# A change to a kernel

A Trainium2 kernel in raw Bass. Each change is traced through the code before it is run; then its result is given, and at the end why.

## The inputs

From the reference program:

~~~python
kernel_name = 'mk_flamingo_gated_d1_seqx_r4_48e99e'
~~~

The reference program's inputs, by name, type and shape:

~~~text
x: float32 [4, 1024, 256]
ctx_1024: float32 [4, 77, 256]
_lenS2: int32 [4]
g_xattn: float32 [1]
g_ffn: float32 [1]
L0_xattn_W: float32 [256, 256]
L0_xattn_b: float32 [256]
L0_ffn_router_w: float32 [8, 256]
L0_ffn_w_gate: float32 [8, 512, 256]
L0_ffn_w_up: float32 [8, 512, 256]
L0_ffn_w_down: float32 [8, 256, 512]
~~~

## The kernel

This version passes the check below. Parts that the changes do not touch are left out, as marked.

~~~python
import concourse.bass as bass
from concourse import mybir
from contextlib import ExitStack
F32 = mybir.dt.float32
F32R = mybir.dt.float32r
F16 = mybir.dt.float16
BF16 = mybir.dt.bfloat16
I32 = mybir.dt.int32
U32 = mybir.dt.uint32
ALU = mybir.AluOpType
ACT = mybir.ActivationFunctionType
AX = mybir.AxisListType
P = 128
BATCH, SEQ, D = 4, 1024, 256
CTX = 77
NE, HID, TOPK = 8, 512, 2
N = BATCH * SEQ
DC, HC = D // P, HID // P
G = 4
GROUPS = N // (G * P)
NT = N // P
QT = SEQ // P
KR = 96
# ... lines 24 to 44 stand in the diff
def moe_flamingo(nc, x, xT, ctx_rows, ctxT, lens, g_x, g_f, w_rows, wT, b_row, b_col, router, weights, out):
    xn_rows = nc.dram_tensor("xn_rows", (N + P, ROW), F32, kind="Internal").ap()
    es = ExitStack()
    with es:
        def sb(name, shape, dt=F32, stack=es):
            return stack.enter_context(nc.sbuf_tensor(name, shape, dt))
        def pb(name, shape, stack):
            return stack.enter_context(nc.psum_tensor(name, shape, F32))
        def sem(name):
# ... lines 54 to 95 stand in the diff
        ones_row = sb("ones_row", [1, CTX], F32, a)
        kst = sb("kst", [KR, BATCH, 6], F32, a)
        kmv = sb("kmv", [KR, BATCH, 2], F32, a)
        lens_i = sb("lens_i", [G, BATCH], I32, a)
        lens_f = sb("lens_f", [G, BATCH], F32, a)
        graw = sb("graw", [P, 2], F32, a)
        kpos = sb("kpos", [G, G, KR], F32, a)
        tri = sb("tri", [P, P], BF16, a)
# ... lines 104 to 110 stand in the diff
        ssq = sb("ssq", [P, 2, G], F32, a)
        mv = sb("mv", [P, G, 2], F32, a)
        mx = sb("mx", [P, 2, G], F32, a)
# ... lines 114 to 146 left out
        high = sb("high", [P, UNITS], I32, a)
        starts = sb("starts", [P, UNITS, NE], F32, a)
        first = sb("first", [P, UNITS], F32, a)
        col = sb("col", [P, UNITS], F32, a)
        sign = sb("sign", [P, TILES], F32, a)
# ... lines 152 to 184 stand in the diff
        lens_loaded = sem("lens_loaded")
        gates_loaded = sem("gates_loaded")
        values_loaded = sem("values_loaded")
        pool_consts = sem("pool_consts")
# ... lines 189 to 196 left out
        wr_copied = sem("wr_copied")
        vw_ready = sem("vw_ready")
# ... lines 199 to 206 stand in the diff
        negmean_ready = sem("negmean_ready")
        ssq_ready = sem("ssq_ready")
# ... lines 209 to 231 left out
        tile_hot = sem("tile_hot")
        list_ready = sem("list_ready")
# ... lines 234 to 253 stand in the diff
        xT_loaded = [sem(f"xT_loaded{i}") for i in range(2)]
# ... lines 255 to 275 stand in the diff
        def _(sp):
            x_v = x.rearrange("(n p) d -> p n d", p=P)
            out_v = out[0:N, :].rearrange("(n p) d -> p n d", p=P)
            xn_v = xn_rows[0:N, :].rearrange("(n p) d -> p n d", p=P)
            xT_v = xT.rearrange("(c p) n -> p c n", p=P)
            def load_x(g):
                sp.dma_start(xg[:, slot_of(g):slot_of(g) + G], x_v[:, g * G:(g + 1) * G, :]
# ... lines 283 to 291 stand in the diff
            sp.wait_ge(kr_zeroed, 1)
            sp.dma_start(kr[0:CTX, :, :], ctx_rows.rearrange("b k d -> k b d")).then_inc(keys_loaded, 16)
            sp.dma_start(kr[CTX:CTX + NE, :, :], router.unsqueeze(1).to_broadcast([NE, BATCH, D])
# ... lines 295 to 299 left out
            sp.wait_ge(scores_ready, 1)
            load_xT(2)
            load_x(2)
            sp.wait_ge(ssq_ready, 1)
            load_x(3)
            for k in range(GROUPS):
                if k + 3 < GROUPS:
                    sp.wait_ge(scores_ready, k + 2)
                    load_xT(k + 3)
                sp.wait_ge(attn_used, k + 1)
                sp.dma_start(out_v[:, k * G:(k + 1) * G, :], xg[:, slot_of(k):slot_of(k) + G]
                             ).then_inc(x2_stored[k % 2], 16)
                if k > 0:
                    store_xn(k - 1)
                if k + 4 < GROUPS:
                    if k > 0:
# ... lines 316 to 343 stand in the diff
            gp = nc.gpsimd
            exact = dict(allow_small_or_imprecise_dtypes=True)
            gp.memset(ones[:], 1.0).then_inc(ones_ready, 1)
# ... lines 347 to 349 left out
            gp.memset(one8[:], 1.0).then_inc(pool_consts, 1)
            pool.wait_ge(pool_consts, 1)
            gp.affine_select(out=ident[:], in_=ident[:], pattern=[[-1, P]], compare_op=ALU.is_equal,
                             fill=0.0, base=0, channel_multiplier=1).then_inc(pool_consts, 1)
# ... lines 354 to 357 left out
            gp.affine_select(out=kpos[:], in_=kpos[:], pattern=[[-1, G], [0, KR]], compare_op=ALU.is_equal,
                             fill=-1.0, base=0, channel_multiplier=1).then_inc(mask_steps, 1)
            pool.wait_ge(lens_loaded, 16)
            gp.tensor_copy(lens_f[:], lens_i[:]).then_inc(pool_consts, 1)
            pool.wait_ge(pool_consts, 3)
            pool.wait_ge(mask_steps, 2)
            for b in range(BATCH):
                gp.tensor_scalar(krow[:, b], kpos[:].rearrange("p t k -> p (t k)"), lens_f[:, b:b + 1], MASKED,
                                 ALU.is_ge, ALU.mult)
                gp.tensor_scalar(qrow[:, b], qpos[:], lens_f[:, b:b + 1], None, ALU.is_ge).then_inc(masks_ready, 1)
            gp.memset(tri[:], 1.0)
            gp.memset(carry[:, 0], 0.0)
            gp.memset(pad_tile[:], 0.0).then_inc(pool_consts, 1)
            pool.wait_ge(pool_consts, 4)
            gp.affine_select(out=tri[:], in_=tri[:], pattern=[[1, P]], compare_op=ALU.is_gt,
                             fill=0.0, base=0, channel_multiplier=-1)
            gp.iota(code[:, 0:NT // 2], [[P, NT // 2]], base=1, channel_multiplier=1, **exact)
            gp.iota(code[:, NT // 2:NT], [[-P, NT // 2]], base=-1, channel_multiplier=-1, **exact)
# ... lines 376 to 384 stand in the diff
            done = [0]
            def step(ins):
                done[0] += 1
                ins.then_inc(pool_steps, 1)
                pool.wait_ge(pool_steps, done[0])
# ... lines 390 to 399 left out
            def normed_rows(k):
                q = k % 2
                pool.wait_ge(bias2_ready, k + 1)
                if k >= 2:
                    pool.wait_ge(xn_stored[q], 16 * (k // 2))
# ... lines 405 to 407 left out
            def routed(k):
                q = k % 2
                pool.wait_ge(chosen, k + 1)
                gp.tensor_tensor(picks[:, k], oh[:, k, 0], oh[:, k, 1], ALU.add).then_inc(picks_ready, 1)
                pool.wait_ge(gap_exp_ready, k + 1)
                gp.tensor_scalar(ed1[:], ed[:, q], 1.0, None, ALU.add).then_inc(gap_sum_ready, 1)
# ... lines 414 to 418 left out
                gp.tensor_tensor(carry[:, k + 1], carry[:, k], npicks[:], ALU.add).then_inc(carry_ready, 1)
            def weighed(k):
# ... lines 421 to 426 left out
                gp.tensor_tensor(pay[:, q, :, CW:ROW], cw[:, 0], cw[:, 1], ALU.add).then_inc(rows_ready, 1)
            scaled_exp(0)
            scaled_exp(1)
            for k in range(GROUPS):
                if k + 2 < GROUPS:
                    scaled_exp(k + 2)
                routed(k)
# ... lines 434 to 449 stand in the diff
                pool.wait_ge(x2_stored[r], 16 * GROUPS // 2)
            pool.wait_ge(y_added, Y_ADDED0)
# ... lines 452 to 462 stand in the diff
                act.dma_start(dst, src).then_inc(done, 16)
            load(lens_i[:], lens.to_broadcast([G, BATCH]), lens_loaded)
# ... lines 465 to 481 left out
            nc.scalar.copy(wT_sb[:, :, D:OW], ET[:, 0:DC * NE].rearrange("p (c k) -> p c k", c=DC)).then_inc(wr_copied, 1)
# ... lines 483 to 502 left out
            def copy_expT(g):
                act.wait_ge(expT_ready, g + 1)
                nc.scalar.copy(eT[:], ET[0:CTX, :]).then_inc(expT_copied, 1)
            def exp_gap(k):
                act.wait_ge(gap_ready, k + 1)
                nc.scalar.activation(ed[:, k % 2], dl[:], ACT.Exp, scale=float(D) ** 0.5).then_inc(gap_exp_ready, 1)
# ... lines 509 to 513 left out
            for b in range(BATCH):
                act.wait_ge(vw_ready, b + 1)
                nc.scalar.copy(vw[:, b], O[0:CTX, b, 0:OW]).then_inc(vw_copied, 1)
# ... lines 517 to 520 left out
            for k in range(GROUPS):
# ... lines 522 to 524 left out
                exp_gap(k)
                if k + 3 < GROUPS:
# ... lines 527 to 592 stand in the diff
            tt, ts, stt = v.tensor_tensor, v.tensor_scalar, v.scalar_tensor_tensor
            both = [P, TOPK, G, NE]
# ... lines 595 to 609 left out
            for b in range(BATCH):
                ts(kr[:, b], kr[:, b], kmv[:, b, 0:1], None, ALU.subtract).then_inc(keys_centred, 1)
            dve.wait_ge(pool_consts, 5)
            steps = [0]
            def mark(ins):
                steps[0] += 1
                ins.then_inc(dve_steps, 1)
                return steps[0]
            def after(step):
                dve.wait_ge(dve_steps, step)
            def by_tile(g):
                return S[:, g % 2, 0:G * KR].rearrange("p (t k) -> p t k", t=G)
            def negated_means(g):
                dve.wait_ge(scores_ready, g + 1)
                ts(negmean[:, g % 2], by_tile(g)[:, :, CTX + NE], -1.0 / D, None, ALU.mult).then_inc(negmean_ready, 1)
# ... lines 625 to 647 left out
            def own_ranks(k):
                dve.wait_ge(ranks_ready, k + 1)
                at = k % 2 * RANKS
# ... lines 651 to 685 left out
            for k in range(GROUPS):
# ... lines 687 to 689 left out
                at = slot_of(k)
# ... lines 691 to 725 left out
                stt(out=nmr2[:, q], in0=mv[:, :, 0], scalar=-1.0, in1=rstd2[:, q],
                    op0=ALU.mult, op1=ALU.mult).then_inc(bias2_ready, 1)
                after(largest)
                tt(out=dl[:], in0=m8[:, :, 1], in1=m8[:, :, 0], op=ALU.subtract).then_inc(gap_ready, 1)
# ... lines 730 to 735 left out
                tt(out=oh[:, k], in0=iota_e[:].unsqueeze(1).unsqueeze(1).to_broadcast(both),
                   in1=mi[:, :, 0:TOPK].rearrange("p t e -> p e t").unsqueeze(3).to_broadcast(both),
                   op=ALU.is_equal).then_inc(chosen, 1)
# ... lines 739 to 754 left out
            dve.wait_ge(chosen, GROUPS)
            ranked = unit_ranks(last_group, own_ranks(last_group))
# ... lines 757 to 767 stand in the diff
            after(begun)
            after(mark(tt(out=starts[:], in0=oh[:].rearrange("p g c t e -> p (g c t) e"),
                          in1=start[:].unsqueeze(1).to_broadcast([P, UNITS, NE]), op=ALU.mult)))
# ... lines 771 to 792 stand in the diff
            empty = mark(ts(none[:], listed, 0.0, pad_row[:], ALU.is_equal, ALU.mult))
            after(upper)
            sized = mark(stt(out=size[:], in0=sign[:], scalar=1.0, in1=listed, op0=ALU.add, op1=ALU.mult))
            after(empty)
            shifted = mark(stt(out=shift[:], in0=sign[:], scalar=-float(N // 4), in1=none[:], op0=ALU.mult, op1=ALU.add))
# ... lines 798 to 852 stand in the diff
            def keep_busy(bank, count):
                cols = bank.shape[-1] // P
# ... lines 855 to 858 left out
            pe.wait_ge(pool_consts, 2)
# ... lines 860 to 865 left out
            pe.wait_ge(krT_copied, BATCH)
            def scores(g):
# ... lines 868 to 872 left out
                at = g * G * P % SEQ // G
# ... lines 874 to 892 left out
            for b in range(BATCH):
# ... lines 894 to 896 left out
                mm(O[0:CTX, b, 0:OW], ones_row[:], brow[:], start=False, stop=True).then_inc(vw_ready, 1)
# ... lines 898 to 908 left out
            def ranks(k):
                pe.wait_ge(picks_ready, k + 1)
                at = k % 2 * RANKS
# ... lines 912 to 916 left out
                mm(to, tri[:], picks[:, k], start=False, stop=True).then_inc(ranks_ready, 1)
            transpose_exp(0)
            pe.wait_ge(vw_copied, BATCH)
# ... lines 920 to 933 left out
                    transpose_exp(k + 2)
            pe.wait_ge(carry_ready, GROUPS)
# ... lines 936 to 1014 stand in the diff
    import concourse.bacc as bacc
    from concourse.bass_utils import run_bass_kernel_spmd
# ... lines 1017 to 1023 left out
    gate, up, down = (by_chunk(np.asarray(w).transpose(0, 2, 1)) for w in (L0_ffn_w_gate, L0_ffn_w_up, L0_ffn_w_down))
    weights = np.concatenate([np.stack([gate, up], axis=3).reshape(NE, P, HALVES, DOWN),
# ... lines 1026 to 1040 left out
    args.append(nc.dram_tensor("out_rows", (N + P, D), F32, kind="ExternalOutput").ap())
# ... lines 1042 to 1044 left out
~~~

## The check

Each version is built for the chip and then run in the instruction-level simulator with its race detector on. The run must end, and the outputs must be finite and agree with the reference within bounds. A version can fail by a data race, a semaphore race, a deadlock, NaN or inf, wrong values, a read of memory that it has not written, or a refusal by the build. The simulator fills memory that was never written with NaN and refuses most reads of bytes that still belong to an earlier tile.

## Change 1, to the kernel above

~~~diff
--- before.py
+++ after.py
@@ -24,21 +24,21 @@
 OW = D + NE
 EPS = 1e-5
 MASKED = -float(2 ** 100)
-TILES = (TOPK * N - NE) // P + NE
-TW = TILES + 1
+PT = 2 * P
+PAIRS = (TOPK * N - NE) // PT + NE
+LEAST = TOPK * N // PT
+TILES = 2 * PAIRS
 UNITS = TOPK * NT
 CU = TOPK * G
+CHUNK = 2 * CU
 ROW = D + NE
 CW = D
-XR = 8
-AHEAD = 6
-TURNS = (TILES - 2) // XR
-HALF_CODE = N // 2
+XR = 4
+AHEAD = 3
 DOWN = 2 * HID
 HALVES, HW = DC, DOWN + HC // DC * D
-CUTS = 4
-PIECE = HALVES * HW // CUTS
-EARLY, LATE = 3, 3
+HALF = HID // 2
+DW = HC // DC * D
 XS = 5
 RANKS = G * NE
 COUNTS, LIST = 2 * RANKS, P
@@ -54,42 +54,24 @@
             return es.enter_context(nc.semaphore(name))
         ident = sb("ident", [P, P])
         gates = sb("gates", [P, 2])
-        tile_expert = sb("tile_expert", [1, TILES], I32)
-        skewed = sb("skewed", [1, 1], I32)
-        tiles_used = sb("tiles_used", [1, 1], I32)
+        pair_expert = sb("pair_expert", [1, PAIRS], I32)
+        pairs_used = sb("pairs_used", [1, 1], I32)
         pad_tile = sb("pad_tile", [P, ROW])
         idx = sb("idx", [P, TILES], I32)
-        lo = ExitStack()
-        raw = [sb(f"raw{h}", [P, NE, HW], F32, lo) for h in range(HALVES)]
-        lo.close()
-        first_half = ExitStack()
-        sb("raw0_before", [P, (NE - LATE) * HW], F32, first_half)
-        qrow = sb("qrow", [G, BATCH, SEQ // G], BF16, first_half)
-        qpos = sb("qpos", [G, SEQ // G], F16, first_half)
-        krow = sb("krow", [G, BATCH, G * KR], BF16, first_half)
-        squares = sb("squares", [P, G, D], F32, first_half)
-        brow = sb("brow", [1, OW], F32, first_half)
-        first_half.close()
-        second_half = ExitStack()
-        sb("raw1_before", [P, (2 * NE - LATE) * HW], F32, second_half)
-        xTg = sb("xTg", [P, 2, DC, G * P], F32, second_half)
-        ex = sb("ex", [P, 2, G, CTX], F32, second_half)
-        exn = sb("exn", [P, 2, G, CTX], F32, second_half)
-        ctxT_sb = sb("ctxT_sb", [P, DC, BATCH * CTX], F32, second_half)
-        wT_sb = sb("wT_sb", [P, DC, OW], F32, second_half)
-        second_half.close()
-        w_low = [sb(f"w_low{h}", [P, NE * HW], F32R) for h in range(HALVES)]
-        li = ExitStack()
-        sb("first_experts", [P, EARLY * HW], F32, li)
-        at_low = sb("at_low", [P, UNITS, P], F16, li)
-        at_tile = sb("at_tile", [P, UNITS, TW], F16, li)
-        li.close()
-        w_high0 = sb("w_high0", [P, NE * HW], F32R)
+        raw = sb("raw", [P, NE, HALVES * HW])
         a = ExitStack()
+        xTg = sb("xTg", [P, 2, DC, G * P], F32, a)
+        ex = sb("ex", [P, 2, G, CTX], F32, a)
+        exn = sb("exn", [P, 2, G, CTX], F32, a)
+        ctxT_sb = sb("ctxT_sb", [P, DC, BATCH * CTX], F32, a)
+        wT_sb = sb("wT_sb", [P, DC, OW], F32, a)
+        qrow = sb("qrow", [G, BATCH, SEQ // G], BF16, a)
+        qpos = sb("qpos", [G, SEQ // G], F16, a)
+        krow = sb("krow", [G, BATCH, G * KR], BF16, a)
+        squares = sb("squares", [P, G, D], F32, a)
+        brow = sb("brow", [1, OW], F32, a)
         kr = sb("kr", [KR, BATCH, D], F32, a)
         w_sb = sb("w_sb", [P, DC, D], F32, a)
-        xg = sb("xg", [P, XS * G, D], F32, a)
-        pay = sb("pay", [P, 2, G, ROW], F32, a)
         vw = sb("vw", [CTX, BATCH, OW], F32, a)
         krT = sb("krT", [P, BATCH, DC, KR], F32, a)
         bcol = sb("bcol", [P, DC], F32, a)
@@ -104,7 +86,7 @@
         ones = sb("ones", [P, P], BF16, a)
         iota_e = sb("iota_e", [P, NE], F32, a)
         iota_p = sb("iota_p", [P, P], F16, a)
-        iota_t = sb("iota_t", [P, TW], F16, a)
+        iota_t = sb("iota_t", [P, TILES], F16, a)
         code = sb("code", [P, NT], F32, a)
         pad_row = sb("pad_row", [P, 1], F32, a)
         negmean = sb("negmean", [P, 2, G], F32, a)
@@ -152,33 +134,34 @@
         size = sb("size", [P, TILES], F32, a)
         none = sb("none", [P, TILES], F32, a)
         shift = sb("shift", [P, TILES], F32, a)
-        need = sb("need", [1, NE], F32, a)
-        skew_f = sb("skew_f", [1, 1], F32, a)
-        soon = sb("soon", [1, NE], F32, a)
-        J = sb("J", [1, TILES], F32, a)
+        J = sb("J", [1, PAIRS], F32, a)
         nti = sb("nti", [P, NE], I32, a)
         nts = sb("nts", [P, NE], I32, a)
         ntf = sb("ntf", [P, NE], F32, a)
         cum = sb("cum", [P, NE], F32, a)
         start = sb("start", [P, NE], F32, a)
         one8 = sb("one8", [P, NE], F32, a)
-        past = sb("past", [1, TILES, NE], F32, a)
-        tex = sb("tex", [1, TILES], F32, a)
+        past = sb("past", [1, PAIRS, NE], F32, a)
+        tex = sb("tex", [1, PAIRS], F32, a)
+        xg = sb("xg", [P, XS * G, D], F32, a)
+        pay = sb("pay", [P, 2, G, ROW], F32, a)
+        at_low = sb("at_low", [P, UNITS, P], F16, a)
+        at_tile = sb("at_tile", [P, UNITS, TILES], F16, a)
         S = pb("S", [P, 2, 512], a)
         ET = pb("ET", [P, 512], a)
         L = pb("L", [P, 512], a)
         O = pb("O", [P, G, 512], a)
         a.close()
-        w_high = [w_high0, sb("w_high1", [P, NE * HW], F32R)]
-        xt = sb("xt", [P, XR, ROW])
-        xtT = sb("xtT", [P, 2, 2, D], F32R)
-        hid = sb("hid", [P, HID])
-        hT = sb("hT", [P, 2, HID], F32R)
+        xt = sb("xt", [P, 2 * XR, ROW])
+        xtT = sb("xtT", [P, 2, 2, DC, PT], F32R)
+        gu = sb("gu", [P, 2, 2, DC, 2, HALF], F32R)
+        dn = sb("dn", [P, 2, 2, DC, DW], F32R)
+        hid = sb("hid", [P, 2, 2, PT])
+        hT = sb("hT", [P, 2, HC, PT], F32R)
         y = sb("y", [P, 2, D])
-        XT = pb("XT", [P, 2, 512], es)
-        GT = pb("GT", [P, 512], es)
-        UP = pb("UP", [P, 512], es)
-        HT = pb("HT", [P, 512], es)
+        XT = pb("XT", [P, DC, PT], es)
+        GT = pb("GT", [P, 2, 512], es)
+        UP = pb("UP", [P, 2, 512], es)
         Y = pb("Y", [P, 2, 512], es)
         kr_zeroed = sem("kr_zeroed")
         keys_loaded = sem("keys_loaded")
@@ -199,8 +182,6 @@
         vw_copied = sem("vw_copied")
         gates_ready = sem("gates_ready")
         raw_loaded = sem("raw_loaded")
-        raw_next = sem("raw_next")
-        raw_late = sem("raw_late")
         dve_steps = sem("dve_steps")
         pool_steps = sem("pool_steps")
         scores_ready = sem("scores_ready")
@@ -234,20 +215,22 @@
         idx_ready = sem("idx_ready")
         tables_ready = sem("tables_ready")
         pads_stored = sem("pads_stored")
-        tileT_ready = sem("tileT_ready")
-        tile_high = sem("tile_high")
-        tile_low = sem("tile_low")
+        xT_ready = sem("xT_ready")
+        x_high = sem("x_high")
+        x_low = sem("x_low")
+        gu_high = [sem(f"gu_high{q}") for q in range(2)]
+        gu_low = [sem(f"gu_low{q}") for q in range(2)]
+        dn_high = sem("dn_high")
+        dn_low = sem("dn_low")
         gate_ready = sem("gate_ready")
         silu_ready = sem("silu_ready")
         up_ready = sem("up_ready")
-        hidden_ready = sem("hidden_ready")
-        hiddenT_ready = sem("hiddenT_ready")
-        hidden_high = sem("hidden_high")
-        hidden_low = sem("hidden_low")
+        hid_ready = sem("hid_ready")
+        hid_high = sem("hid_high")
+        hid_low = sem("hid_low")
         down_ready = sem("down_ready")
         y_ready = sem("y_ready")
         y_added = sem("y_added")
-        weight_high = sem("weight_high")
         passed_sp = sem("passed_sp")
         passed_act = sem("passed_act")
         x_loaded = [sem(f"x_loaded{i}") for i in range(3)]
@@ -255,21 +238,29 @@
         x2_stored = [sem(f"x2_stored{i}") for i in range(2)]
         xn_stored = [sem(f"xn_stored{i}") for i in range(2)]
         tile_loaded = [sem(f"tile_loaded{i}") for i in range(XR)]
-        RAW_LATE0 = 16 * HALVES * 2
+        SILU0 = HID0 = LOW0 = DOWN0 = Y_READY0 = 2
         Y_ADDED0 = 16 * 2
         KEYS, GATES, VALUES = 16 * 2, 16 * 2, 16 * 5
         def slot_of(g):
             return g % XS * G
         def rows(g, t):
             return xg[:, slot_of(g) + t]
-        def last_tiles(eng, tile):
-            used = eng.value_load(tiles_used[:], min_val=TOPK * N // P, max_val=TILES)
-            def rest(j):
-                if j < TILES:
+        def gate_up_of(e, q):
+            return raw[:, bass.ds(e, 1), :].rearrange("p e (h n) -> p (e h) n", h=HALVES)[:, :, 0:DOWN].rearrange(
+                "p h (w n) -> p h w n", w=2)[:, :, :, q * HALF:(q + 1) * HALF]
+        def down_of(e):
+            return raw[:, bass.ds(e, 1), :].rearrange("p e (h n) -> p (e h) n", h=HALVES)[:, :, DOWN:HW]
+        def each_pair(eng, turn):
+            with eng.Fori(0, LEAST // XR) as i:
+                carried = None
+                for s in range(XR):
+                    carried = turn(XR * i + s, s, i, carried)
+            used = eng.value_load(pairs_used[:], min_val=LEAST, max_val=PAIRS)
+            def rest(j, carried):
+                if j < PAIRS:
                     with eng.If(used > j):
-                        tile(j)
-                        rest(j + 1)
-            rest(TURNS * XR)
+                        rest(j + 1, turn(j, j % XR, j // XR, carried, PAIRS - 1 - j))
+            rest(LEAST, None)
             return used
         block = es.enter_context(nc.Block())
         @block.sync
@@ -283,9 +274,10 @@
                              ).then_inc(x_loaded[g % 3], 16)
             def load_xT(g):
                 sp.dma_start(xTg[:, g % 2], xT_v[:, :, g * G * P:(g + 1) * G * P]).then_inc(xT_loaded[g % 2], 16)
-            def load_weights(e, done):
-                for h in range(HALVES):
-                    sp.dma_start(raw[h][:, e, :], weights[e, :, h]).then_inc(done, 16)
+            def load_weights(e):
+                if e > 0:
+                    sp.wait_ge(raw_loaded, 16 * e)
+                sp.dma_start(raw[:, e], weights[e].rearrange("p h n -> p (h n)")).then_inc(raw_loaded, 16)
             def store_xn(g):
                 sp.wait_ge(rows_ready, g + 1)
                 sp.dma_start(xn_v[:, g * G:(g + 1) * G, :], pay[:, g % 2]).then_inc(xn_stored[g % 2], 16)
@@ -316,28 +308,21 @@
                         sp.wait_ge(x2_stored[(k - 1) % 2], 16 * ((k - 1) // 2 + 1))
                     sp.wait_ge(ssq_ready, k + 2)
                     load_x(k + 4)
-                if k >= GROUPS - EARLY:
-                    load_weights(k - (GROUPS - EARLY), raw_loaded if k == GROUPS - EARLY else raw_next)
+                if GROUPS // 2 <= k < GROUPS - 1:
+                    load_weights(k - GROUPS // 2)
             store_xn(GROUPS - 1)
-            sp.sem_inc(raw_late, RAW_LATE0)
-            load_weights(EARLY, raw_late)
-            load_weights(EARLY + 1, raw_late)
+            for e in range(GROUPS // 2 - 1, NE):
+                load_weights(e)
+            sp.sem_inc(silu_ready, SILU0)
+            sp.sem_inc(hid_ready, HID0)
+            sp.sem_inc(hid_low, LOW0)
+            sp.sem_inc(down_ready, DOWN0)
+            sp.sem_inc(y_ready, Y_READY0)
             sp.wait_ge(tables_ready, 1)
-            is_skewed = sp.value_load(skewed[:], min_val=0, max_val=1)
-            with sp.If(is_skewed == 1):
-                for e in range(EARLY + 2, NE):
-                    load_weights(e, raw_late)
-            sp.wait_ge(y_added, 16 * (XR + 1) + Y_ADDED0)
-            with sp.If(is_skewed == 0):
-                load_weights(EARLY + 2, raw_late)
-                load_weights(EARLY + 3, raw_late)
-            sp.wait_ge(y_added, 16 * (2 * XR + 1) + Y_ADDED0)
-            with sp.If(is_skewed == 0):
-                load_weights(EARLY + 4, raw_late)
             for s in range(XR):
-                sp.wait_ge(tile_loaded[s], 16 * ((TILES - 1 - s) // XR + 1))
-            used = sp.value_load(tiles_used[:], min_val=TOPK * N // P, max_val=TILES)
-            sp.wait_ge(y_added, 16 * used + Y_ADDED0)
+                sp.wait_ge(tile_loaded[s], 32 * ((PAIRS - 1 - s) // XR + 1))
+            used = sp.value_load(pairs_used[:], min_val=LEAST, max_val=PAIRS)
+            sp.wait_ge(y_added, 32 * used + Y_ADDED0)
             sp.sem_inc(passed_sp)
         @block.gpsimd
         def _(pool):
@@ -376,9 +361,8 @@
             gp.iota(pad_row[:], [[1, 1]], base=N + 1, channel_multiplier=1, **exact)
             gp.iota(iota_e[:], [[1, NE]], base=0, channel_multiplier=0, **exact)
             gp.iota(iota_p[:], [[1, P]], base=0, channel_multiplier=0, **exact)
-            gp.iota(iota_t[:], [[1, TW]], base=0, channel_multiplier=0, **exact)
-            gp.iota(J[:], [[1, TILES]], base=0, channel_multiplier=0, **exact)
-            gp.iota(need[:], [[CUTS, NE]], base=2, channel_multiplier=0, **exact).then_inc(pool_consts, 1)
+            gp.iota(iota_t[:], [[1, TILES]], base=0, channel_multiplier=0, **exact)
+            gp.iota(J[:], [[2, PAIRS]], base=0, channel_multiplier=0, **exact).then_inc(pool_consts, 1)
             gp.dma_start(xn_rows[N:N + P, :], pad_tile[:]).then_inc(pads_stored, 16)
             gp.dma_start(out[N:N + P, :], pad_tile[:, 0:D]).then_inc(y_added, Y_ADDED0)
             pool.wait_ge(gates_ready, 1)
@@ -434,16 +418,20 @@
                 normed_rows(k)
                 weighed(k)
             def gather(j):
+                s = j % XR
                 if j >= XR:
-                    pool.wait_ge(y_ready, j - XR + 1)
-                gp.indirect_dma_start(out=xt[:, j % XR, :], out_offset=None, in_=xn_rows,
-                                      in_offset=bass.IndirectOffsetOnAxis(ap=idx[:, j:j + 1], axis=0)
-                                      ).then_inc(tile_loaded[j % XR], 16)
+                    pool.wait_ge(y_ready, 2 * (j - XR) + 2 + Y_READY0)
+                for t in range(2):
+                    gp.indirect_dma_start(out=xt[:, 2 * s + t, :], out_offset=None, in_=xn_rows,
+                                          in_offset=bass.IndirectOffsetOnAxis(ap=idx[:, 2 * j + t:2 * j + t + 1], axis=0)
+                                          ).then_inc(tile_loaded[s], 16)
             def add(j):
-                pool.wait_ge(y_ready, j + 1)
-                pool.wait_ge(y_added, 16 * j + Y_ADDED0)
-                gp.indirect_dma_start(out=out, out_offset=bass.IndirectOffsetOnAxis(ap=idx[:, j:j + 1], axis=0),
-                                      in_=y[:, j % 2, :], in_offset=None, compute_op=ALU.add).then_inc(y_added, 16)
+                pool.wait_ge(y_added, 32 * j + Y_ADDED0)
+                for t in range(2):
+                    pool.wait_ge(y_ready, 2 * j + t + 1 + Y_READY0)
+                    gp.indirect_dma_start(
+                        out=out, out_offset=bass.IndirectOffsetOnAxis(ap=idx[:, 2 * j + t:2 * j + t + 1], axis=0),
+                        in_=y[:, t, :], in_offset=None, compute_op=ALU.add).then_inc(y_added, 16)
             pool.wait_ge(pads_stored, 16)
             for r in range(2):
                 pool.wait_ge(xn_stored[r], 16 * GROUPS // 2)
@@ -452,11 +440,18 @@
             pool.wait_ge(idx_ready, 1)
             for j in range(AHEAD):
                 gather(j)
-            for j in range(TURNS * XR):
+            for j in range(LEAST):
                 add(j)
                 gather(j + AHEAD)
-            gather(TILES - 1)
-            last_tiles(pool, add)
+            for j in range(LEAST + AHEAD, PAIRS):
+                gather(j)
+            used = pool.value_load(pairs_used[:], min_val=LEAST, max_val=PAIRS)
+            def rest(j):
+                if j < PAIRS:
+                    with pool.If(used > j):
+                        add(j)
+                        rest(j + 1)
+            rest(LEAST)
         @block.scalar
         def _(act):
             def load(dst, src, done):
@@ -527,66 +522,59 @@
                     sum_squares(k + 3)
                 if k + 2 < GROUPS:
                     copy_expT(k + 2)
-            def cut_high(e, h, at, size):
-                return nc.scalar.copy(w_high[h][:, bass.ds(e * HW + at, size)],
-                                      raw[h][:, bass.ds(e, 1), at:at + size].rearrange("p e n -> p (e n)"))
-            def cut_all_high(e):
-                for h in range(HALVES):
-                    last = cut_high(e, h, 0, HW)
-                last.then_inc(weight_high, 1)
-            act.wait_ge(raw_loaded, 16 * HALVES)
-            cut_all_high(0)
-            act.wait_ge(raw_next, 16 * HALVES * (EARLY - 1))
-            def tile_highs(j, s):
-                act.wait_ge(tileT_ready, j + 1)
-                nc.scalar.copy(xtT[:, s % 2, 0], XT[:, s % 2, 0:D]).then_inc(tile_high, 1)
-            def silu(j, s):
-                act.wait_ge(gate_ready, j + 1)
-                nc.scalar.activation(hid[:], GT[:], ACT.Silu).then_inc(silu_ready, 1)
-            def hidden_highs(j):
-                act.wait_ge(hiddenT_ready, j + 1)
-                nc.scalar.copy(hT[:, 0], HT[:]).then_inc(hidden_high, 1)
+            def weights_of(j):
+                return act.value_load(pair_expert[0:1, bass.ds(j, 1)], min_val=0, max_val=NE - 1)
+            def cut_gate_up(j, e, q):
+                act.wait_ge(up_ready, 2 * j + q - 1)
+                nc.scalar.copy(gu[:, 0, q], gate_up_of(e, q)).then_inc(gu_high[q], 1)
+            def cut_down(j, e, b):
+                act.wait_ge(down_ready, 2 * j - 2 + DOWN0)
+                nc.scalar.copy(dn[:, 0, b], down_of(e)).then_inc(dn_high, 1)
+            def tile_highs(j, b):
+                act.wait_ge(xT_ready, j + 1)
+                nc.scalar.copy(xtT[:, b, 0], XT[:]).then_inc(x_high, 1)
+            def silu(j, q):
+                act.wait_ge(gate_ready, 2 * j + q + 1)
+                act.wait_ge(hid_low, 2 * j + q - 1 + LOW0)
+                nc.scalar.activation(hid[:, q].rearrange("p h t -> p (h t)"), GT[:, q], ACT.Silu).then_inc(silu_ready, 1)
+            def hid_highs(j, q):
+                act.wait_ge(hid_ready, 2 * j + q + 1 + HID0)
+                nc.scalar.copy(hT[:, 0, 2 * q:2 * q + 2], hid[:, q]).then_inc(hid_high, 1)
             def weigh(j, s, e):
-                act.wait_ge(down_ready, j + 1)
-                act.wait_ge(y_added, 16 * (j - 1) + Y_ADDED0)
-                nc.scalar.mul(y[:, s % 2], Y[:, s % 2, 0:D], xt[:, s, bass.ds(e + CW, 1)]).then_inc(y_ready, 1)
+                act.wait_ge(y_added, 32 * j + Y_ADDED0)
+                for t in range(2):
+                    act.wait_ge(down_ready, 2 * j + t + 1 + DOWN0)
+                    nc.scalar.mul(y[:, t], Y[:, t, 0:D], xt[:, 2 * s + t, bass.ds(e + CW, 1)]).then_inc(y_ready, 1)
             act.wait_ge(tables_ready, 1)
-            is_skewed = act.value_load(skewed[:], min_val=0, max_val=1)
-            with act.If(is_skewed == 1):
-                act.wait_ge(raw_late, 16 * HALVES * (NE - EARLY) + RAW_LATE0)
-                act.wait_ge(idx_ready, 1)
-                for r in range(2):
-                    act.wait_ge(xn_stored[r], 16 * GROUPS // 2)
-                    act.wait_ge(x2_stored[r], 16 * GROUPS // 2)
-                for e in range(1, NE):
-                    cut_all_high(e)
+            e = act.value_load(pair_expert[0:1, 0:1], min_val=0, max_val=NE - 1)
+            act.wait_ge(raw_loaded, 16 * e + 16)
+            act.sem_inc(passed_act)
+            for q in range(2):
+                nc.scalar.copy(gu[:, 0, q], gate_up_of(e, q)).then_inc(gu_high[q], 1)
+            nc.scalar.copy(dn[:, 0, 0], down_of(e)).then_inc(dn_high, 1)
             tile_highs(0, 0)
             tile_highs(1, 1)
             silu(0, 0)
-            def turn(j, s, after=2, piece_of=None):
-                hidden_highs(j)
-                e = act.value_load(tile_expert[0:1, bass.ds(j, 1)], min_val=0, max_val=NE - 1)
-                if after > 0:
-                    silu(j + 1, s + 1)
-                if after > 1:
-                    tile_highs(j + 2, s + 2)
-                if piece_of is not None:
-                    with act.If(is_skewed == 0):
-                        at = s % CUTS * PIECE
-                        cut_high(piece_of, at // HW, at % HW, PIECE).then_inc(weight_high, 1)
+            def turn(j, s, i, e=None, behind=2):
+                if e is None:
+                    e = weights_of(j)
+                e1 = None
+                if behind > 0:
+                    e1 = weights_of(j + 1)
+                    act.wait_ge(raw_loaded, 16 * e1 + 16)
+                    cut_gate_up(j + 1, e1, 0)
+                hid_highs(j, 0)
+                silu(j, 1)
+                if behind > 1:
+                    tile_highs(j + 2, s % 2)
+                hid_highs(j, 1)
+                if behind > 0:
+                    silu(j + 1, 0)
+                    cut_gate_up(j + 1, e1, 1)
+                    cut_down(j + 1, e1, (s + 1) % 2)
                 weigh(j, s, e)
-            with act.Fori(0, NE // 2 - 1) as i:
-                act.wait_ge(raw_late, 16 * HALVES * 2 * i + RAW_LATE0)
-                act.sem_inc(passed_act)
-                for s in range(XR):
-                    turn(XR * i + s, s, piece_of=2 * i + 1 + s // CUTS)
-            act.wait_ge(raw_late, 16 * HALVES * (NE - EARLY) + RAW_LATE0)
-            for s in range(XR):
-                turn(XR * (NE // 2 - 1) + s, s, piece_of=NE - 1 if s < CUTS else None)
-            with act.Fori(NE // 2, TURNS) as i:
-                for s in range(XR):
-                    turn(XR * i + s, s)
-            last_tiles(act, lambda j: turn(j, j % XR, TILES - 1 - j))
+                return e1
+            each_pair(act, turn)
         @block.vector
         def _(dve):
             v = nc.vector
@@ -757,11 +745,11 @@
             placed = low_places(last_group, low_bits(last_group, ranked))
             high_bits = mark(v.tensor_single_scalar(high[:], rank[:], P.bit_length() - 1, ALU.logical_shift_right))
             dve.wait_ge(counts_ready, 1)
-            counted = mark(ts(nti[:], L[:, COUNTS:COUNTS + NE], float(P - 1), None, ALU.add))
+            counted = mark(ts(nti[:], L[:, COUNTS:COUNTS + NE], float(PT - 1), None, ALU.add))
             after(placed)
             at_lows(last_group)
             after(counted)
-            after(mark(v.tensor_single_scalar(nts[:], nti[:], P.bit_length() - 1, ALU.logical_shift_right)))
+            after(mark(ts(nts[:], nti[:], PT.bit_length() - 1, 1, ALU.logical_shift_right, ALU.logical_shift_left)))
             after(mark(v.tensor_copy(ntf[:], nts[:])))
             after(mark(v.tensor_tensor_scan(cum[:], one8[:], ntf[:], 0.0, ALU.mult, ALU.add)))
             begun = mark(tt(out=start[:], in0=cum[:], in1=ntf[:], op=ALU.subtract))
@@ -771,22 +759,10 @@
             after(mark(v.tensor_reduce(first[:], starts[:], axis=AX.X, op=ALU.add)))
             after(high_bits)
             after(mark(tt(out=col[:], in0=first[:], in1=high[:], op=ALU.add)))
-            for u in range(UNITS):
-                last = ts(at_tile[:, u], iota_t[:], col[:, u:u + 1], None, ALU.is_equal)
-                if u % CU == CU - 1:
-                    last.then_inc(tile_hot, 1)
-            passed = mark(tt(out=past[:], in0=J[:].unsqueeze(2).to_broadcast([1, TILES, NE]),
-                             in1=cum[0:1, :].unsqueeze(1).to_broadcast([1, TILES, NE]), op=ALU.is_ge))
-            early = mark(tt(out=soon[:], in0=start[0:1, :], in1=need[:], op=ALU.is_lt))
-            after(passed)
-            owner = mark(v.tensor_reduce(tex[:], past[:], axis=AX.X, op=ALU.add))
-            after(early)
-            any_early = mark(v.tensor_reduce(skew_f[:], soon[0:1, 1:NE], axis=AX.X, op=ALU.max))
-            v.tensor_copy(tiles_used[:], cum[0:1, NE - 1:NE])
-            after(owner)
-            ts(tile_expert[:], tex[:], float(NE - 1), None, ALU.min)
-            after(any_early)
-            v.tensor_copy(skewed[:], skew_f[:]).then_inc(tables_ready, 1)
+            for c in range(0, UNITS, CHUNK):
+                tt(out=at_tile[:, c:c + CHUNK], in0=iota_t[:].unsqueeze(1).to_broadcast([P, CHUNK, TILES]),
+                   in1=col[:, c:c + CHUNK].unsqueeze(2).to_broadcast([P, CHUNK, TILES]),
+                   op=ALU.is_equal).then_inc(tile_hot, 1)
             dve.wait_ge(list_ready, 1)
             listed = L[:, LIST:LIST + TILES]
             upper = mark(ts(sign[:], listed, 0.0, -2.0, ALU.is_lt, ALU.mult))
@@ -798,55 +774,53 @@
             after(sized)
             after(shifted)
             stt(out=idx[:], in0=size[:], scalar=-1.0, in1=shift[:], op0=ALU.add, op1=ALU.add).then_inc(idx_ready, 1)
-            def cut_low(e, h, at, size):
-                return tt(out=w_low[h][:, bass.ds(e * HW + at, size)],
-                          in0=raw[h][:, bass.ds(e, 1), at:at + size].rearrange("p e n -> p (e n)"),
-                          in1=w_high[h][:, bass.ds(e * HW + at, size)].bitcast(F32), op=ALU.subtract)
-            def cut_all_low(e):
-                dve.wait_ge(weight_high, e + 1)
-                for h in range(HALVES):
-                    cut_low(e, h, 0, HW)
-            cut_all_low(0)
-            def tile_lows(j, s):
-                dve.wait_ge(tile_high, j + 1)
-                tt(out=xtT[:, s % 2, 1], in0=XT[:, s % 2, 0:D], in1=xtT[:, s % 2, 0].bitcast(F32),
-                   op=ALU.subtract).then_inc(tile_low, 1)
-            def gate_up(j, s):
-                dve.wait_ge(up_ready, j + 1)
-                tt(out=hid[:], in0=hid[:], in1=UP[:], op=ALU.mult).then_inc(hidden_ready, 1)
-            def hidden_lows(j):
-                dve.wait_ge(hidden_high, j + 1)
-                tt(out=hT[:, 1], in0=HT[:], in1=hT[:, 0].bitcast(F32), op=ALU.subtract).then_inc(hidden_low, 1)
-            is_skewed = dve.value_load(skewed[:], min_val=0, max_val=1)
-            with dve.If(is_skewed == 1):
-                for e in range(1, NE):
-                    cut_all_low(e)
+            after(mark(tt(out=past[:], in0=J[:].unsqueeze(2).to_broadcast([1, PAIRS, NE]),
+                          in1=cum[0:1, :].unsqueeze(1).to_broadcast([1, PAIRS, NE]), op=ALU.is_ge)))
+            after(mark(v.tensor_reduce(tex[:], past[:], axis=AX.X, op=ALU.add)))
+            ts(pairs_used[:], cum[0:1, NE - 1:NE], 0.5, None, ALU.mult)
+            ts(pair_expert[:], tex[:], float(NE - 1), None, ALU.min).then_inc(tables_ready, 1)
+            dve.wait_ge(tables_ready, 1)
+            def low_of(out, whole, high):
+                return tt(out=out, in0=whole, in1=high.bitcast(F32), op=ALU.subtract)
+            def weights_of(j):
+                return dve.value_load(pair_expert[0:1, bass.ds(j, 1)], min_val=0, max_val=NE - 1)
+            def cut_gate_up(j, e, q):
+                dve.wait_ge(gu_high[q], j + 1)
+                low_of(gu[:, 1, q], gate_up_of(e, q), gu[:, 0, q]).then_inc(gu_low[q], 1)
+            def cut_down(j, e, b):
+                dve.wait_ge(dn_high, j + 1)
+                low_of(dn[:, 1, b], down_of(e), dn[:, 0, b]).then_inc(dn_low, 1)
+            def tile_lows(j, b):
+                dve.wait_ge(x_high, j + 1)
+                low_of(xtT[:, b, 1], XT[:], xtT[:, b, 0]).then_inc(x_low, 1)
+            def gate_up(j, q):
+                dve.wait_ge(silu_ready, 2 * j + q + 1 + SILU0)
+                dve.wait_ge(up_ready, 2 * j + q + 1)
+                wide = hid[:, q].rearrange("p h t -> p (h t)")
+                tt(out=wide, in0=wide, in1=UP[:, q], op=ALU.mult).then_inc(hid_ready, 1)
+            def hid_lows(j, q):
+                dve.wait_ge(hid_high, 2 * j + q + 1)
+                low_of(hT[:, 1, 2 * q:2 * q + 2], hid[:, q], hT[:, 0, 2 * q:2 * q + 2]).then_inc(hid_low, 1)
+            e = dve.value_load(pair_expert[0:1, 0:1], min_val=0, max_val=NE - 1)
+            cut_gate_up(0, e, 0)
             tile_lows(0, 0)
+            cut_gate_up(0, e, 1)
             tile_lows(1, 1)
-            dve.wait_ge(silu_ready, 1)
-            gate_up(0, 0)
-            def turn(j, s, after=2, piece_of=None):
-                hidden_lows(j)
-                if after > 1:
-                    tile_lows(j + 2, s + 2)
-                if after == 1:
-                    dve.wait_ge(silu_ready, j + 2)
-                if after > 0:
-                    gate_up(j + 1, s + 1)
-                if piece_of is not None:
-                    with dve.If(is_skewed == 0):
-                        dve.wait_ge(weight_high, j + 2)
-                        at = s % CUTS * PIECE
-                        cut_low(piece_of, at // HW, at % HW, PIECE)
-            with dve.Fori(0, NE // 2 - 1) as i:
-                for s in range(XR):
-                    turn(XR * i + s, s, piece_of=2 * i + 1 + s // CUTS)
-            for s in range(XR):
-                turn(XR * (NE // 2 - 1) + s, s, piece_of=NE - 1 if s < CUTS else None)
-            with dve.Fori(NE // 2, TURNS) as i:
-                for s in range(XR):
-                    turn(XR * i + s, s)
-            last_tiles(dve, lambda j: turn(j, j % XR, TILES - 1 - j))
+            cut_down(0, e, 0)
+            def turn(j, s, i, e=None, behind=2):
+                gate_up(j, 0)
+                if behind > 0:
+                    e1 = weights_of(j + 1)
+                    cut_gate_up(j + 1, e1, 0)
+                hid_lows(j, 0)
+                gate_up(j, 1)
+                if behind > 1:
+                    tile_lows(j + 2, s % 2)
+                hid_lows(j, 1)
+                if behind > 0:
+                    cut_gate_up(j + 1, e1, 1)
+                    cut_down(j + 1, e1, (s + 1) % 2)
+            each_pair(dve, turn)
         @block.tensor
         def _(pe):
             mm = nc.tensor.matmul
@@ -936,79 +910,70 @@
             mm(L[:, COUNTS:COUNTS + NE], ones[:], carry[:, GROUPS], start=True, stop=True).then_inc(counts_ready, 1)
             ranks(GROUPS - 1)
             pe.wait_ge(low_ready, GROUPS)
-            for k in range(GROUPS):
-                pe.wait_ge(tile_hot, k + 1)
-                for u in range(k * CU, (k + 1) * CU):
-                    last = mm(L[:, LIST:LIST + TW], at_low[:, u], at_tile[:, u], start=(u == 0), stop=(u == UNITS - 1))
+            for c in range(UNITS // CHUNK):
+                pe.wait_ge(tile_hot, c + 1)
+                for u in range(c * CHUNK, (c + 1) * CHUNK):
+                    last = mm(L[:, LIST:LIST + TILES], at_low[:, u], at_tile[:, u], start=(u == 0), stop=(u == UNITS - 1))
             last.then_inc(list_ready, 1)
             keep_busy(O[:, G - 1], 16)
-            def expert(j):
-                return pe.value_load(tile_expert[0:1, bass.ds(j, 1)], min_val=0, max_val=NE - 1)
-            def transpose_tile(s):
+            def transpose_pair(j, s, i):
+                pe.wait_ge(tile_loaded[s], 32 * (i + 1))
+                pe.wait_ge(x_low, j)
+                for t in range(2):
+                    for c in range(DC):
+                        last = nc.tensor.transpose(XT[:, c, t * P:(t + 1) * P], xt[:, 2 * s + t, c * P:(c + 1) * P], ident[:])
+                last.then_inc(xT_ready, 1)
+            HI_LO = ((0, 0), (0, 1), (1, 0))
+            def first_layer(bank, b, q, w):
+                for h in range(2):
+                    for c in range(DC):
+                        for n, (px, pw) in enumerate(HI_LO):
+                            last = mm(bank[:, h * PT:(h + 1) * PT], gu[:, pw, q, c, w, h * P:(h + 1) * P], xtT[:, b, px, c],
+                                      start=(c == 0 and n == 0), stop=(c == DC - 1 and n == 2))
+                return last
+            def gate(j, b, q):
+                pe.wait_ge(gu_low[q], j + 1)
+                pe.wait_ge(silu_ready, 2 * j + q - 1 + SILU0)
+                first_layer(GT[:, q], b, q, 0).then_inc(gate_ready, 1)
+            def up(j, b, q):
+                pe.wait_ge(hid_ready, 2 * j + q - 1 + HID0)
+                first_layer(UP[:, q], b, q, 1).then_inc(up_ready, 1)
+            def down(j, b):
+                pe.wait_ge(dn_low, j + 1)
+                pe.wait_ge(y_ready, 2 * j + Y_READY0)
+                for q in range(2):
+                    pe.wait_ge(hid_low, 2 * j + q + 1 + LOW0)
+                    for t in range(2):
+                        for c in range(2):
+                            for px, pw in HI_LO:
+                                last = mm(Y[:, t, 0:D], hT[:, px, 2 * q + c, t * P:(t + 1) * P],
+                                          dn[:, pw, b, q, c * D:(c + 1) * D],
+                                          start=(q == 0 and c == 0 and px == 0 and pw == 0),
+                                          stop=(q == 1 and c == 1 and px == 1))
+                        if q == 1:
+                            last.then_inc(down_ready, 1)
+            pe.wait_ge(tile_loaded[0], 32)
+            for t in range(2):
                 for c in range(DC):
-                    last = nc.tensor.transpose(XT[:, s % 2, c * P:(c + 1) * P], xt[:, s % XR, c * P:(c + 1) * P], ident[:])
-                last.then_inc(tileT_ready, 1)
-            parts = (w_high, w_low)
-            HI_LO = ((0, 0), (0, 1), (1, 0))
-            def first_layer(bank, s, e, k):
-                for c in range(DC):
-                    for n, (px, pw) in enumerate(HI_LO):
-                        last = mm(bank[:], xtT[:, s % 2, px, c * P:(c + 1) * P],
-                                  parts[pw][c][:, bass.ds(e * HW + k * HID, HID)],
-                                  start=(c == 0 and n == 0), stop=(c == DC - 1 and n == 2))
-                return last
-            def gate(j, s, e):
-                pe.wait_ge(tile_low, j + 1)
-                first_layer(GT, s, e, 0).then_inc(gate_ready, 1)
-            def up(j, s, e):
-                first_layer(UP, s, e, 1).then_inc(up_ready, 1)
-            def transpose_hidden(j, s):
-                pe.wait_ge(hidden_ready, j + 1)
-                for c in range(HC):
-                    last = nc.tensor.transpose(HT[:, c * P:(c + 1) * P], hid[:, c * P:(c + 1) * P], ident[:])
-                last.then_inc(hiddenT_ready, 1)
-            def down(j, s, e):
-                pe.wait_ge(hidden_low, j + 1)
-                for px in range(2):
-                    for c in range(HC):
-                        for pw in range(2 - px):
-                            last = mm(Y[:, s % 2, 0:D], hT[:, px, c * P:(c + 1) * P],
-                                      parts[pw][c // (HC // DC)][:, bass.ds(e * HW + DOWN + c % (HC // DC) * D, D)],
-                                      start=(px == 0 and c == 0 and pw == 0), stop=(px == 1 and c == HC - 1))
-                last.then_inc(down_ready, 1)
-            def turn(j, s, turns, e=None, e1=None, after=2):
-                e2 = None
-                transpose_hidden(j, s)
-                if after > 0:
-                    if e1 is None:
-                        e1 = expert(j + 1)
-                    gate(j + 1, s + 1, e1)
-                if after > 1:
-                    pe.wait_ge(tile_loaded[(s + 2) % XR], 16 * (turns + 1 + (s + 2) // XR))
-                    transpose_tile(s + 2)
-                if after > 0:
-                    up(j + 1, s + 1, e1)
-                if after > 1:
-                    e2 = expert(j + 2)
-                if e is None:
-                    e = expert(j)
-                down(j, s, e)
-                return e1, e2
-            pe.wait_ge(tables_ready, 1)
-            e = expert(0)
-            for j in range(2):
-                pe.wait_ge(tile_loaded[j], 16)
-                transpose_tile(j)
-            gate(0, 0, e)
-            up(0, 0, e)
-            with pe.Fori(0, TURNS) as i:
-                e, e1 = None, None
-                for s in range(XR):
-                    e, e1 = turn(XR * i + s, s, i, e, e1)
-            known = [None, None]
-            def tile(j):
-                known[:] = turn(j, j % XR, TURNS, *known, TILES - 1 - j)
-            last_tiles(pe, tile)
+                    last = nc.tensor.transpose(XT[:, c, t * P:(t + 1) * P], xt[:, t, c * P:(c + 1) * P], ident[:])
+            last.then_inc(xT_ready, 1)
+            pe.wait_ge(x_low, 1)
+            gate(0, 0, 0)
+            transpose_pair(1, 1, 0)
+            up(0, 0, 0)
+            def turn(j, s, i, none=None, behind=2):
+                b = s % 2
+                gate(j, b, 1)
+                up(j, b, 1)
+                if behind > 1:
+                    transpose_pair(j + 2, (s + 2) % XR, i + (s + 2) // XR)
+                if behind > 0:
+                    pe.wait_ge(x_low, j + 2)
+                    gate(j + 1, 1 - b, 0)
+                down(j, b)
+                if behind > 0:
+                    up(j + 1, 1 - b, 0)
+            each_pair(pe, turn)
 def kernel(x, ctx_1024, _lenS2, g_xattn, g_ffn, L0_xattn_W, L0_xattn_b, L0_ffn_router_w, L0_ffn_w_gate,
            L0_ffn_w_up, L0_ffn_w_down):
     import numpy as np
~~~

### Trace

1. The diff in order.
- Constants: PT=256, PAIRS, LEAST, TILES=2*PAIRS, CHUNK, XR=4, AHEAD=3.
- Allocations: one `raw`. The old-phase tensors are grouped under `a`, overlaid afterwards by `xt, xtT, gu, dn, hid, hT, y`. PSUM becomes XT one bank, and GT, UP, Y two each.
- Semaphores: `xT_ready, x_high, x_low, gu_high/low, dn_high/low, hid_*` are new, with offsets SILU0, HID0, LOW0, DOWN0, Y_READY0 = 2.
- `each_pair` replaces `last_tiles`.
- SP: `load_weights` is serialised on `raw_loaded`. Five `sem_inc` seed the offsets, and the end waits count pairs.
- Pool: gather and add move two tiles per pair.
- ACT and DVE: weights are cut per pair, and the tables move after `idx`.
- PE: the list is made in chunks, and there are new gate/up/down turns with hidden units on partitions.

2. Sizes. N=4096. PAIRS = (8192-8)//256+8 = 31+8 = 39. TILES = 78, LEAST = 8192/256 = 32, `each_pair` loops 32//4 = 8 times, then a guarded tail covers j=32..38. UNITS=64, CHUNK=16, so `tile_hot` is waited for at 1, 2, 3 and 4, matching four increments. LIST=128 plus 78 columns stays inside L's 512.

3. SBUF. `raw` is 8*3072*4 = 98304 bytes. The late set is 8448+8192+16384+16384+4096+8192+2048 = 63744. About 160 KiB for `raw` and the late set is well under the roughly 208 KiB the Trainium skill gives as usable per partition; the old-phase set under `a` is not counted here.

4. PSUM phase change. New banks: XT 0, GT 1-2, UP 3-4, Y 5-6. Does `up(0, 0, 0)` overwrite L in bank 3 while DVE reads `listed`? PE dropped its wait on `tables_ready`, but `pe.wait_ge(tile_loaded[0], 32)` follows a gather issued after `pool.wait_ge(idx_ready, 1)`, and `idx` is computed after every read of L. `keep_busy(O[:, G-1], 16)` uses bank 7, which no new tensor holds.

5. Accumulation groups. In `first_layer` the h=0 group is finished before h=1 starts in the same bank. The second start clears bits, not data, so h=0's sums stay. In `down`, t=0 and t=1 interleave over q, but `Y[:, t]` are separate banks.

6. Seeds. SP adds 2 to `silu_ready`, `hid_ready`, `hid_low`, `down_ready`, `y_ready`, in that order. Can PE's own increments meet `act.wait_ge(down_ready, 2 * j - 2 + DOWN0)` at j=1, value 2, before SP's? `down(0)` waits for `y_ready` 2, which SP raises after `down_ready`; ACT raises `y_ready` only once `down_ready` is 3. The seed is always first. `gate(0,0)` waits for `silu_ready` 1, which only SP can supply, since `silu(0,0)` waits on `gate_ready`. `up(0,0)` needs `hid_ready` 1 in the same way.

7. Weights. SP loads e=0 at k=4, then e=1..7, each behind `raw_loaded >= 16*e`. Only one load is in flight at a time, so ACT's `16 * e + 16` names complete loads. DVE reads `raw` only after `gu_high` or `dn_high`.

8. Buffers in a middle turn, j=5. `cut_gate_up(6, e1, 0)` waits for `up_ready` 11, which is up(5,0), the last reader of gu half 0; half 1 waits for 12, up(5,1). `transpose_pair(7)` waits for `x_low` 7, so pair 6's XT has been read, and it follows up(5,1), so xtT slot 1 is free. `silu(5,0)` waits for `hid_low` 11, and hid_lows(4,0) brings it to 8+0+1+2 = 11. `cut_down(6)` waits for `down_ready` 12, which is down(4). `gate_up(5,0)` waits for `up_ready` 11, and up(5,0) is issued after down(4), so hT is free. All close.

9. The overlay on xg. Could DVE write `hT` over a group whose x2 store is pending? `cut_down(0, e, 0)` on DVE follows `tile_lows(1, 1)`, which depends on gathers that Pool issues after waiting for `x2_stored` and `xn_stored`, and every `hid_lows` stands behind both. ACT's `dn[:,0,0]` is earlier and covers only the first 4 KiB of dn, which lies over `w_sb` and `vw`, not over xg.

10. Pool's main loop. The head gathers 0, 1, 2. For j=0..31 it runs `add(j)` then `gather(j+3)`, reaching gather(34). gather(3) needs no wait. gather(4), at j=1, waits for `y_ready` 2*0+2+2 = 4, pair 0 weighed, and add(1) has already seen more. gather(34), at j=31, waits for 2*30+4 = 64, while add(31) has already required 2*31+1+1+2 = 66. No stall.

11. Pool's remaining gathers: `for j in range(LEAST + AHEAD, PAIRS)` gives j = 35, 36, 37, 38, all before any further `add`.
- gather(35) waits for 2*31+4 = 66: met by pair 31.
- gather(36) waits for 2*32+4 = 68: pair 32 must be weighed. If `pairs_used` is 32, nobody does that, and Pool stops here. Otherwise `weigh(32)` waits for `y_added >= 32*32+32` = 1056, met by adds 0..31, and Pool goes on.
- gather(37) waits for 2*33+4 = 70: both tiles of pair 33 must be weighed.

12. Can pair 33 be weighed? `weigh` begins with `act.wait_ge(y_added, 32 * j + Y_ADDED0)`, for j=33 that is 1088, so add(32) must have landed. add(32) is issued by `rest(LEAST)`, which stands after the gather loop on the same Pool queue. Pool holds at gather(37) for `y_ready` 70, ACT holds at weigh(33) for `y_added` 1088, and the only source of those 32 is behind Pool's wait. With 32 or 33 pairs used, pair 33 is never run and Pool waits for ever just the same.

13. Is there another source? `y_ready` is raised by ACT's `weigh` and SP's 2; `y_added` by the pad DMA's 32 and the adds. Neither can make up the missing amounts. SP's end also waits on `tile_loaded` for all 39 pairs: slot 1 needs 32*((38-1)//4+1) = 320, ten gathers, the last of which is gather(37). So SP hangs as well.

14. New operands. The int32 shift pair `ALU.logical_shift_right, ALU.logical_shift_left` by 8 and 1 rounds to pairs of tiles. `J` steps by 2 against `cum` in tiles, and `pairs_used` is half the last sum. The matmuls use 128 stationary columns and 256 moving ones, within one bank. No illegal operand shows.

15. Weighing. The steady loop is ordered, and the seeds are ordered. The last remainder gathers need y from pairs that wait for adds Pool has not yet issued or, with 32 or 33 pairs used, from pairs that never run, so the hang holds on every schedule and for every value of `pairs_used`. A race over the overlay placement is only possible, not shown. The forecast is a hang near the end of the expert phase.

Verdict before the run: it deadlocks (chance of passing: 4 in 100).

### Result

The version failed with a data race.

~~~text
RaceCondition: Single-core race (core 0)
READ(out_rows) without proper synchronization with prior op WRITE(out_rows) that updates y_added to 528, but this READ only waited on y_added >= 512. Both are SDMA packets (numbered per (queue, engine) ring, over the whole run, in the order their producers registered them): prior is packet #68 on SWDGE queue 0 (qPoolDynamic) engine 12; current is packet #69 on SWDGE queue 0 (qPoolDynamic) engine 12: same ring (engine 12), but no packet from #68 up to (not including) #69 carries DMB, and a bit on the later packet itself orders nothing before it. Remedy: DMB on the earlier packet (or one between [cut]
Prior Instruction I-718 :  PL DMACopy out=[dt.float32@out_rows_set:[[256, 4224], [1, 256]]] in=[dt.float32@y_set:[[512, 128], [1, 256]], dt.int32@idx_set+30:[[78, 128], [1, 1]], R[Pool_last_index_716]] queue=qPoolDynamic mode=Copy oob_is_err=True cce_op=AluOpType.add single_packet=False ant_dge_precooked=False  update:S[y_added]+=16
Current Instruction I-722 :  PL DMACopy out=[dt.float32@out_rows_set:[[256, 4224], [1, 256]]] in=[dt.float32@y_set+256:[[512, 128], [1, 256]], dt.int32@idx_set+31:[[78, 128], [1, 1]], R[Pool_last_index_720]] queue=qPoolDynamic mode=Copy oob_is_err=True cce_op=AluOpType.add single_packet=False ant_dge_precooked=False  update:S[y_added]+=16
~~~

## Trying a fix

I-718 is the add of idx column 30, pair 15 tile 0, and brings `y_added` to 528. I-722 adds column 31 and reads `out_rows` after waiting only for 512 = 32 * 15 + `Y_ADDED0`. Change 1 moved that wait outside `for t in range(2)`, so neither the one ring nor `y_ready` orders tile 1's read after tile 0's write. The remedy text is cut. Each add must wait for the one before it, counted by `t`. Steps 11 to 13 also found a cycle that this stop hid: gathers 37 and 38 precede the adds they need. Gathers 35 to 38 belong beside the tail adds, guarded as PE's `transpose_pair(j + 2)` is. SP must then count only the unconditional gathers; PE has waited for the others before the last `down`.

~~~diff
--- before.py
+++ after.py
@@ -321,5 +321,5 @@
             sp.wait_ge(tables_ready, 1)
             for s in range(XR):
-                sp.wait_ge(tile_loaded[s], 32 * ((PAIRS - 1 - s) // XR + 1))
+                sp.wait_ge(tile_loaded[s], 32 * ((LEAST + AHEAD - 1 - s) // XR + 1))
             used = sp.value_load(pairs_used[:], min_val=LEAST, max_val=PAIRS)
             sp.wait_ge(y_added, 32 * used + Y_ADDED0)
@@ -427,6 +427,6 @@
                                           ).then_inc(tile_loaded[s], 16)
             def add(j):
-                pool.wait_ge(y_added, 32 * j + Y_ADDED0)
                 for t in range(2):
+                    pool.wait_ge(y_added, 32 * j + 16 * t + Y_ADDED0)
                     pool.wait_ge(y_ready, 2 * j + t + 1 + Y_READY0)
                     gp.indirect_dma_start(
@@ -444,10 +444,10 @@
                 add(j)
                 gather(j + AHEAD)
-            for j in range(LEAST + AHEAD, PAIRS):
-                gather(j)
             used = pool.value_load(pairs_used[:], min_val=LEAST, max_val=PAIRS)
             def rest(j):
                 if j < PAIRS:
                     with pool.If(used > j):
+                        if LEAST < j <= PAIRS - AHEAD:
+                            gather(j + AHEAD - 1)
                         add(j)
                         rest(j + 1)
~~~

Tile 1 of pair 15 now waits for 528. In the tail, j=33 to 36 gather pairs 35 to 38, each after pair j-2 was weighed, and PE's turn j reads exactly that pair. Unconditional gathers 0 to 34 give SP counts 288, 288, 288 and 256. No space changes. The risk is a further fault in the tail, which the first run had not finished: a value error or a race over reused slots. Chance of passing: 80 in 100.

The patched version passed the check.

The run confirms the patch in the simulator; the patched version was not run on a chip. It cures both faults, though no hunk was tested alone. It gives up the overlap of a pair's two adds. The tail gathers keep the order of the main loop: `gather(j + AHEAD - 1)` still stands after `add(j - 1)` and before `add(j)`. gather(36) is not among the gathers that precede the adds they need: `weigh(32)` needs adds 0 to 31, already issued; gather(36) sticks only with 32 pairs used.

## Why change 1 failed

The rule is on the DMA page of the Trainium skill: an accumulating DMA beside another access of the same bytes must wait for the earlier DMA's semaphore, because it reads its destination and writes it later. The earlier kernel kept it with `16 * j + Y_ADDED0` before every single add.

The flagged bytes are likely pad rows: one expert's real rows are distinct, but both tiles of a pair can name the same row from `pad_row`.

The second fault has its own rule: a wait may count only work that surely runs whenever the wait does, and that work may need nothing that stands later on the waiting queue.

On a chip a lost pad-row addition would likely lose only zero: `pad_tile` zeroes those rows of `xn_rows` and `out`, weights included. So this race itself likely harms no checked value. The second fault would hang a chip.

The trace in hindsight. Step 10 ran `add(j)` only for stalls, and step 15 declared "The steady loop is ordered" without opening `add`. It assumed that one wait per pair orders both DMAs, although the printed body has two `compute_op=ALU.add` transfers after that wait.

Step 15 also forecast the hang and allowed a race only over the overlay; the race reported lies in `add(15)`, before the remainder gathers.

The hang of steps 11 to 13 stands by the code, though no run reached it: the first run stopped at the race. The patched version lacks it, since each remainder gather now stands under `used > j` and asks only for pair j-2, whose adds are already issued.

To carry over. When one accumulating DMA per turn becomes several that may touch the same bytes, check that each waits for the full completion of the earlier ones on those bytes; a wait ahead of the inner loop orders them behind the earlier turns, not behind one another.
